# GAT stage: first-column softmax rescale factors from a masked three-column exponential and a narrower lane selector, with the setup of both constants

A Trainium2 kernel in raw Bass, reviewed for correctness before it was run.

## The reference

~~~python
import numpy as np
import jax
import jax.numpy as jnp
def _softmax(x, axis=-1):
    return jax.nn.softmax(x, axis=axis)
def _gelu(x):
    return jax.nn.gelu(x, approximate=True)
def _silu(x):
    return jax.nn.silu(x)
def _sigmoid(x):
    return jax.nn.sigmoid(x)
def _layernorm(x, axis=-1, eps=1e-05):
    m = jnp.mean(x, axis=axis, keepdims=True)
    v = jnp.var(x, axis=axis, keepdims=True)
    return (x - m) / jnp.sqrt(v + eps)
def _scatter_add(tgt, idx, src, axis=0):
    return tgt.at[idx].add(src)
def _segment_sum(src, seg, n):
    return jax.ops.segment_sum(src, seg, n)
kernel_name = 'mk_gnn_preln_d2_gnn_r8_4a5d30'
def setup_inputs(seed: int=0):
    np.random.seed(seed)
    _w = jnp.asarray
    def _rec_inputs():
        import jax
        import jax.numpy as jnp
        _gk = jax.random.key(seed)
        x = -0.000202 + 1 * jax.random.normal(jax.random.fold_in(_gk, 1), (6250, 256), jnp.float32)
        _s = jax.random.randint(jax.random.fold_in(_gk, 2), (50000,), 0, 6250, jnp.int32)
        _d = jax.random.randint(jax.random.fold_in(_gk, 3), (50000,), 0, 6250, jnp.int32)
        _loop = jnp.arange(6250, dtype=jnp.int32)
        src = jnp.concatenate([_s, _d, _loop])
        dst = jnp.concatenate([_d, _s, _loop])
        _o = jnp.argsort(dst, stable=True)
        src = src[_o]
        dst = dst[_o]
        edge_attr_4 = 0.00121237 + 1.00026 * jax.random.normal(jax.random.fold_in(_gk, 12), (106250, 4), jnp.float32)
        edge_attr_8 = jax.random.uniform(jax.random.fold_in(_gk, 13), (106250, 8), jnp.float32, 0.0, 1)
        node_vec1 = jax.random.uniform(jax.random.fold_in(_gk, 14), (6250, 1), jnp.float32, 0.0, 1)
        return (x, src, dst, edge_attr_4, edge_attr_8, node_vec1)
    x, src, dst, edge_attr_4, edge_attr_8, node_vec1 = _rec_inputs()
    def _L0_gnn_setup():
        import jax, jax.numpy as jnp
        import numpy as np
        N = 3125
        E = 50000
        MUL = 64
        NB = 8
        RN = 64
        NUM_NEIGH = 16.0
        INV_SQRT3 = 1.0 / np.sqrt(3.0)
        def _forward(node_input, node_attr, edge_attr, edge_length_embedded, W_sc0, W_sc1, W_lin1_0, W_lin1_1, fc_w0, fc_w1, W_lin2_0, W_lin2_1, edge_src, edge_dst):
            Nn = node_input.shape[0]
            z = node_attr
            x0 = node_input[:, :MUL]
            x1 = node_input[:, MUL:].reshape(Nn, MUL, 3)
            inv_m = 1.0 / np.sqrt(MUL)
            s0 = x0 @ W_sc0 * z * inv_m
            s1 = jnp.einsum('nuc,uv->nvc', x1, W_sc1) * z[:, :, None] * inv_m
            h0 = x0 @ W_lin1_0 * z * inv_m
            h1 = jnp.einsum('nuc,uv->nvc', x1, W_lin1_1) * z[:, :, None] * inv_m
            hid = jax.nn.silu(edge_length_embedded @ fc_w0 / np.sqrt(NB))
            w = hid @ fc_w1 / np.sqrt(RN)
            wA, wB, wC, wD = (w[:, :MUL], w[:, MUL:2 * MUL], w[:, 2 * MUL:3 * MUL], w[:, 3 * MUL:])
            xs0 = h0[edge_src]
            xs1 = h1[edge_src]
            sh0 = edge_attr[:, :1]
            sh1 = edge_attr[:, 1:4]
            midA = wA * xs0 * sh0
            midD = wD * jnp.einsum('euc,ec->eu', xs1, sh1) * INV_SQRT3
            midB = (wB * xs0)[:, :, None] * sh1[:, None, :]
            midC = wC[:, :, None] * xs1 * sh0[:, None, :]
            mid0 = jnp.concatenate([midA, midD], axis=1)
            mid1 = jnp.concatenate([midB, midC], axis=1)
            inv_nb = 1.0 / np.sqrt(NUM_NEIGH)
            y0 = jax.ops.segment_sum(mid0, edge_dst, num_segments=Nn) * inv_nb
            y1 = jax.ops.segment_sum(mid1.reshape(mid1.shape[0], -1), edge_dst, num_segments=Nn).reshape(Nn, 2 * MUL, 3) * inv_nb
            inv_2m = 1.0 / np.sqrt(2 * MUL)
            o0 = y0 @ W_lin2_0 * z * inv_2m
            o1 = jnp.einsum('nuc,uv->nvc', y1, W_lin2_1) * z[:, :, None] * inv_2m
            c_s = np.float32(np.sin(np.pi / 8.0))
            c_x = np.float32(np.cos(np.pi / 8.0))
            out0 = c_s * s0 + c_x * o0
            out1 = c_s * s1 + c_x * o1
            return jnp.concatenate([out0, out1.reshape(Nn, 3 * MUL)], axis=1)
        key = jax.random.key(seed)
        ks = jax.random.split(key, 14)
        f32 = jnp.float32
        return {'node_input': jax.random.normal(ks[0], (N, 4 * MUL), f32), 'node_attr': jnp.ones((N, 1), f32), 'edge_src': jax.random.randint(ks[1], (E,), 0, N, dtype=jnp.int32), 'edge_dst': jax.random.randint(ks[2], (E,), 0, N, dtype=jnp.int32), 'edge_attr': jax.random.normal(ks[3], (E, 4), f32), 'edge_length_embedded': jax.random.uniform(ks[4], (E, NB), f32), 'W_sc0': jax.random.normal(ks[5], (MUL, MUL), f32), 'W_sc1': jax.random.normal(ks[6], (MUL, MUL), f32), 'W_lin1_0': jax.random.normal(ks[7], (MUL, MUL), f32), 'W_lin1_1': jax.random.normal(ks[8], (MUL, MUL), f32), 'fc_w0': jax.random.normal(ks[9], (NB, RN), f32), 'fc_w1': jax.random.normal(ks[10], (RN, 4 * MUL), f32), 'W_lin2_0': jax.random.normal(ks[11], (2 * MUL, MUL), f32), 'W_lin2_1': jax.random.normal(ks[12], (2 * MUL, MUL), f32)}
    _L0_gnn_all = _L0_gnn_setup()
    _L0_gnn_in = {k: v for k, v in _L0_gnn_all.items() if k in ('W_sc0', 'W_sc1', 'W_lin1_0', 'W_lin1_1', 'fc_w0', 'fc_w1', 'W_lin2_0', 'W_lin2_1')}
    del _L0_gnn_all
    def _L1_gnn_setup():
        import jax, jax.numpy as jnp
        import numpy as np
        N_NODES = 1250
        N_EDGES = 40000
        FEA = 256
        HID = 256
        HEADS = 4
        ODIM = HID // HEADS
        NEG_SLOPE = 0.2
        def _gat_layer(x, W, al, ar, b, src, dst):
            n = x.shape[0]
            z = (x @ W).reshape(n, HEADS, ODIM)
            el = jnp.sum(z * al, axis=-1)
            er = jnp.sum(z * ar, axis=-1)
            e = jax.nn.leaky_relu(el[src] + er[dst], negative_slope=NEG_SLOPE)
            e_max = jax.ops.segment_max(e, dst, num_segments=n)
            ex = jnp.exp(e - e_max[dst])
            denom = jax.ops.segment_sum(ex, dst, num_segments=n)
            alpha = ex / denom[dst]
            msg = z[src] * alpha[:, :, None]
            out = jax.ops.segment_sum(msg, dst, num_segments=n)
            out = out + x.reshape(n, HEADS, ODIM)
            out = out + b.reshape(HEADS, ODIM)
            out = jax.nn.elu(out)
            return out.reshape(n, HID)
        key = jax.random.key(seed)
        ks = jax.random.split(key, 12)
        inp = {'features': jax.random.normal(ks[0], (N_NODES, FEA), dtype=jnp.float32), 'src': jax.random.randint(ks[1], (N_EDGES,), 0, N_NODES, dtype=jnp.int32), 'dst': jax.random.randint(ks[2], (N_EDGES,), 0, N_NODES, dtype=jnp.int32), 'W0': jax.random.normal(ks[3], (FEA, HID), dtype=jnp.float32) * (1.0 / np.sqrt(FEA)), 'al0': jax.random.normal(ks[4], (HEADS, ODIM), dtype=jnp.float32) * 0.1, 'ar0': jax.random.normal(ks[5], (HEADS, ODIM), dtype=jnp.float32) * 0.1, 'b0': jnp.zeros((HID,), dtype=jnp.float32), 'W1': jax.random.normal(ks[6], (HID, HID), dtype=jnp.float32) * (1.0 / np.sqrt(HID)), 'al1': jax.random.normal(ks[7], (HEADS, ODIM), dtype=jnp.float32) * 0.1, 'ar1': jax.random.normal(ks[8], (HEADS, ODIM), dtype=jnp.float32) * 0.1, 'b1': jnp.zeros((HID,), dtype=jnp.float32)}
        return inp
    _L1_gnn_all = _L1_gnn_setup()
    _L1_gnn_in = {k: v for k, v in _L1_gnn_all.items() if k in ('W0', 'al0', 'ar0', 'b0', 'W1', 'al1', 'ar1', 'b1')}
    del _L1_gnn_all
    return {'x': x, 'src': src, 'dst': dst, 'edge_attr_4': edge_attr_4, 'edge_attr_8': edge_attr_8, 'node_vec1': node_vec1, 'L0_gnn_W_sc0': _L0_gnn_in['W_sc0'], 'L0_gnn_W_sc1': _L0_gnn_in['W_sc1'], 'L0_gnn_W_lin1_0': _L0_gnn_in['W_lin1_0'], 'L0_gnn_W_lin1_1': _L0_gnn_in['W_lin1_1'], 'L0_gnn_fc_w0': _L0_gnn_in['fc_w0'], 'L0_gnn_fc_w1': _L0_gnn_in['fc_w1'], 'L0_gnn_W_lin2_0': _L0_gnn_in['W_lin2_0'], 'L0_gnn_W_lin2_1': _L0_gnn_in['W_lin2_1'], 'L1_gnn_W0': _L1_gnn_in['W0'], 'L1_gnn_al0': _L1_gnn_in['al0'], 'L1_gnn_ar0': _L1_gnn_in['ar0'], 'L1_gnn_b0': _L1_gnn_in['b0'], 'L1_gnn_W1': _L1_gnn_in['W1'], 'L1_gnn_al1': _L1_gnn_in['al1'], 'L1_gnn_ar1': _L1_gnn_in['ar1'], 'L1_gnn_b1': _L1_gnn_in['b1']}
def reference(x, src, dst, edge_attr_4, edge_attr_8, node_vec1, L0_gnn_W_sc0, L0_gnn_W_sc1, L0_gnn_W_lin1_0, L0_gnn_W_lin1_1, L0_gnn_fc_w0, L0_gnn_fc_w1, L0_gnn_W_lin2_0, L0_gnn_W_lin2_1, L1_gnn_W0, L1_gnn_al0, L1_gnn_ar0, L1_gnn_b0, L1_gnn_W1, L1_gnn_al1, L1_gnn_ar1, L1_gnn_b1):
    import jax
    import jax.numpy as jnp
    def _L0_gnn_ref(node_input, node_attr, edge_src, edge_dst, edge_attr, edge_length_embedded, W_sc0, W_sc1, W_lin1_0, W_lin1_1, fc_w0, fc_w1, W_lin2_0, W_lin2_1):
        import jax, jax.numpy as jnp
        import numpy as np
        N = 3125
        E = 50000
        MUL = 64
        NB = 8
        RN = 64
        NUM_NEIGH = 16.0
        INV_SQRT3 = 1.0 / np.sqrt(3.0)
        def _forward(node_input, node_attr, edge_attr, edge_length_embedded, W_sc0, W_sc1, W_lin1_0, W_lin1_1, fc_w0, fc_w1, W_lin2_0, W_lin2_1, edge_src, edge_dst):
            Nn = node_input.shape[0]
            z = node_attr
            x0 = node_input[:, :MUL]
            x1 = node_input[:, MUL:].reshape(Nn, MUL, 3)
            inv_m = 1.0 / np.sqrt(MUL)
            s0 = x0 @ W_sc0 * z * inv_m
            s1 = jnp.einsum('nuc,uv->nvc', x1, W_sc1) * z[:, :, None] * inv_m
            h0 = x0 @ W_lin1_0 * z * inv_m
            h1 = jnp.einsum('nuc,uv->nvc', x1, W_lin1_1) * z[:, :, None] * inv_m
            hid = jax.nn.silu(edge_length_embedded @ fc_w0 / np.sqrt(NB))
            w = hid @ fc_w1 / np.sqrt(RN)
            wA, wB, wC, wD = (w[:, :MUL], w[:, MUL:2 * MUL], w[:, 2 * MUL:3 * MUL], w[:, 3 * MUL:])
            xs0 = h0[edge_src]
            xs1 = h1[edge_src]
            sh0 = edge_attr[:, :1]
            sh1 = edge_attr[:, 1:4]
            midA = wA * xs0 * sh0
            midD = wD * jnp.einsum('euc,ec->eu', xs1, sh1) * INV_SQRT3
            midB = (wB * xs0)[:, :, None] * sh1[:, None, :]
            midC = wC[:, :, None] * xs1 * sh0[:, None, :]
            mid0 = jnp.concatenate([midA, midD], axis=1)
            mid1 = jnp.concatenate([midB, midC], axis=1)
            inv_nb = 1.0 / np.sqrt(NUM_NEIGH)
            y0 = jax.ops.segment_sum(mid0, edge_dst, num_segments=Nn) * inv_nb
            y1 = jax.ops.segment_sum(mid1.reshape(mid1.shape[0], -1), edge_dst, num_segments=Nn).reshape(Nn, 2 * MUL, 3) * inv_nb
            inv_2m = 1.0 / np.sqrt(2 * MUL)
            o0 = y0 @ W_lin2_0 * z * inv_2m
            o1 = jnp.einsum('nuc,uv->nvc', y1, W_lin2_1) * z[:, :, None] * inv_2m
            c_s = np.float32(np.sin(np.pi / 8.0))
            c_x = np.float32(np.cos(np.pi / 8.0))
            out0 = c_s * s0 + c_x * o0
            out1 = c_s * s1 + c_x * o1
            return jnp.concatenate([out0, out1.reshape(Nn, 3 * MUL)], axis=1)
        return _forward(node_input, node_attr, edge_attr, edge_length_embedded, W_sc0, W_sc1, W_lin1_0, W_lin1_1, fc_w0, fc_w1, W_lin2_0, W_lin2_1, edge_src, edge_dst)
    def _L1_gnn_ref(features, src, dst, W0, al0, ar0, b0, W1, al1, ar1, b1):
        import jax, jax.numpy as jnp
        import numpy as np
        N_NODES = 1250
        N_EDGES = 40000
        FEA = 256
        HID = 256
        HEADS = 4
        ODIM = HID // HEADS
        NEG_SLOPE = 0.2
        def _gat_layer(x, W, al, ar, b, src, dst):
            n = x.shape[0]
            z = (x @ W).reshape(n, HEADS, ODIM)
            el = jnp.sum(z * al, axis=-1)
            er = jnp.sum(z * ar, axis=-1)
            e = jax.nn.leaky_relu(el[src] + er[dst], negative_slope=NEG_SLOPE)
            e_max = jax.ops.segment_max(e, dst, num_segments=n)
            ex = jnp.exp(e - e_max[dst])
            denom = jax.ops.segment_sum(ex, dst, num_segments=n)
            alpha = ex / denom[dst]
            msg = z[src] * alpha[:, :, None]
            out = jax.ops.segment_sum(msg, dst, num_segments=n)
            out = out + x.reshape(n, HEADS, ODIM)
            out = out + b.reshape(HEADS, ODIM)
            out = jax.nn.elu(out)
            return out.reshape(n, HID)
        x = _gat_layer(features, W0, al0, ar0, b0, src, dst)
        x = _gat_layer(x, W1, al1, ar1, b1, src, dst)
        return x
    h = jnp.maximum(_layernorm(x, axis=-1), 0.0)
    x = x + _L0_gnn_ref(h, node_vec1, src, dst, edge_attr_4, edge_attr_8, L0_gnn_W_sc0, L0_gnn_W_sc1, L0_gnn_W_lin1_0, L0_gnn_W_lin1_1, L0_gnn_fc_w0, L0_gnn_fc_w1, L0_gnn_W_lin2_0, L0_gnn_W_lin2_1)
    h = jnp.maximum(_layernorm(x, axis=-1), 0.0)
    x = x + _L1_gnn_ref(h, src, dst, L1_gnn_W0, L1_gnn_al0, L1_gnn_ar0, L1_gnn_b0, L1_gnn_W1, L1_gnn_al1, L1_gnn_ar1, L1_gnn_b1)
    return x
_drawn_inputs = setup_inputs
def setup_inputs(seed=0):
    import zlib
    import numpy as np
    out = dict(_drawn_inputs(seed))
    spreads = {'L1_gnn_b0': (0.0, 0.1), 'L1_gnn_b1': (0.0, 0.1)}
    factors = {}
    for name, (base, spread) in spreads.items():
        noise = np.random.default_rng([zlib.crc32(name.encode()), seed]).standard_normal(out[name].shape)
        drawn = base * np.exp(spread * noise) if base else spread * noise
        out[name] = jnp.asarray(drawn.astype(out[name].dtype))
    for name, factor in factors.items():
        out[name] = (out[name] * factor).astype(out[name].dtype)
    return out
~~~

## The kernel before

This version passed the check below.

Parts that the change does not touch are left out, as marked.

~~~python
from contextlib import ExitStack
import concourse.bass as bass
from concourse import mybir
F32 = mybir.dt.float32
I32 = mybir.dt.int32
ACT = mybir.ActivationFunctionType
ALU = mybir.AluOpType
AX = mybir.AxisListType
P = 128
N = 6250
E = 106250
D = 256
MUL = 64
HEADS = 4
HF = D // HEADS
NBAS = 8
RN = 64
G = 8
GE = G * P
NG = -(-E // GE)
NTILES = NG * G
EP = NG * GE
NW = 128
NB = 4
TW = NW // NB
PB = 2 * P
NPB = 2 * -(-(N + NW) // (2 * PB))
NC = NPB * PB
NT = NC // P
SPARE = NC - NW
QV = 3
VP = -(-(NG + NC // TW + 12) // QV)
VT = QV * VP
QT = VT // 4
REAL = NPB - 1
MIN_QUADS, MAX_QUADS = -(-NG // 4), -(-(NG + N // TW) // 4)
TR = G * HEADS
LANES = HEADS * G
SCRATCH = 9476
ZW = D + 2 * HEADS
LOW = -1.0e38
EPS = 1e-5
INV_M = MUL ** -0.5
C_S = 0.3826834261417389
C_X = 0.9238795042037964
OUT_SCALE = C_X * (2 * MUL) ** -0.5 / 4.0 * RN ** -0.5
INV_SQRT3 = 3.0 ** -0.5
NEG_SLOPE = 0.2
class Mem:
    pass
def allocate(nc, ctx, io):
# ... lines 52 to 54 left out
    def sb(name, shape, dt=F32):
        return ctx.enter_context(nc.sbuf_tensor(name, shape, dt))
    def dram(name, shape, dt=F32):
        return nc.dram_tensor(name, shape, dt, kind="Internal").ap()
# ... lines 59 to 66 left out
    m.steps_f = dram("steps_f", (1, VT))
    m.nodes = sb("nodes", [P, 5 * NC])
    m.scratch = sb("scratch", [P, SCRATCH])
    m.src = sb("src_sb", [P, NTILES], I32)
    m.dst = sb("dst_sb", [P, NTILES], I32)
    m.sh = sb("sh_sb", [P, NTILES * 4])
    m.minus_base = sb("minus_base", [P, VT])
    m.tab = sb("tab", [1, 3 * VT + 1 + 3 * QT], I32)
    m.first = sb("first", [P, NG, NB + 1])
    m.pick_cols = sb("pick_cols", [P, 2 * NW])
    m.quarters = sb("quarters", [P, NB])
    m.drop = sb("drop", [P, TW])
    m.nsteps = sb("nsteps", [1, 2], I32)
    m.nvec = sb("nvec", [P, 3 * NT])
    m.ident = sb("ident", [P, P])
    m.cols = sb("cols", [P, TW])
    m.fc0 = sb("fc0_sb", [2 * NBAS, P])
    m.fc1 = sb("fc1_sb", [P, 4 * MUL])
    m.lin1 = sb("lin1_sb", [P, 2, 4 * MUL])
    m.lin2 = sb("lin2_sb", [P, 2, MUL])
    m.wz = [sb(f"wz{l}", [P, 2, ZW]) for l in range(2)]
    m.bias = [sb(f"bias{l}", [P, 2]) for l in range(2)]
    m.headsel = sb("headsel", [HEADS, 2, P])
    m.eps = sb("eps", [P, 1])
    m.lane_sel = sb("lane_sel", [LANES, 2 * P + HEADS])
    return m
def table_group(m, v):
    return m.tab[0:1, bass.ds(v, 1)]
def table_base(m, v):
    return m.tab[0:1, bass.ds(v + (VT + 1), 1)]
def load_group(eng, m, v):
    return eng.value_load(table_group(m, v), min_val=0, max_val=NG - 1)
def load_base(eng, m, v):
    return eng.value_load(table_base(m, v), min_val=0, max_val=SPARE)
def load_columns(eng, m, v):
    return eng.value_load(m.tab[0:1, bass.ds(v + (2 * VT + 1), 1)], min_val=0, max_val=NW)
def load_block(eng, m, quad):
    return eng.value_load(m.tab[0:1, bass.ds(quad + (3 * VT + 1), 1)], min_val=0, max_val=NPB - 1)
def load_rest(eng, m, last_quad):
    first = eng.value_load(m.tab[0:1, bass.ds(last_quad + (3 * VT + 1 + QT), 1)], min_val=0, max_val=REAL - 1)
    lead = eng.value_load(m.tab[0:1, bass.ds(last_quad + (3 * VT + 1 + 2 * QT), 1)], min_val=1, max_val=MAX_QUADS)
    return first, lead
def load_last_quad(eng, m):
    return eng.value_load(m.nsteps[0:1, 1:2], min_val=MIN_QUADS - 1, max_val=MAX_QUADS - 1)
PAIRS = 2 * D
X_SLOTS = 8
ROW_SLOTS = 3
def pairs_of(t, n):
    return t[n * PB:(n + 1) * PB, :].rearrange("(p t) d -> p (t d)", t=2)
# ... lines 116 to 121 left out
def front_stage(nc, m):
    io = m.io
    V = nc.vector
    with ExitStack() as ctx:
        def sem(name):
            return m.sems.enter_context(nc.semaphore("fr_" + name))
        def ps(name):
            return ctx.enter_context(nc.psum_tensor("fr_" + name, [P, 512], F32))
# ... lines 130 to 183 left out
        (s_bn, s_mv, s_sd, s_rs, s_nm, s_rz, s_h, s_h_pool, s_pT, s_hT, s_pO, s_rows, s_skip) = [
            sem(n) for n in ("bn", "mv", "sd", "rs", "nm", "rz", "h", "h_pool", "pT", "hT", "pO", "rows", "skip")]
        (s_ends, s_edges, s_dstrows, s_lin1, s_nvec, s_w, s_zero, s_blank, s_ident, s_iota, s_lanes, s_heads, s_sel, s_dve, s_pairs,
         s_first, s_places, s_bc, s_tab, s_tabback, s_flags, s_attT, s_att_wT, s_att, s_att_out) = [
            sem(n) for n in ("ends", "edges", "dstrows", "lin1", "nvec", "weights", "zeroed", "blank", "ident", "iota", "lanes",
                             "heads", "sel", "dve", "pairs", "first", "places", "rows_broadcast", "table_stored", "table_loaded",
                             "flags_stored", "attT", "att_wT", "att", "att_out")]
        WEIGHTS = 2 + 2 + 3 + 6 + 6
# ... lines 192 to 194 left out
        def _(sp):
# ... lines 196 to 202 left out
            def first_layer():
                sp.wait_ge(s_zero, 1)
                for c in range(2):
                    for half in range(2):
                        rows = slice(half * MUL, half * MUL + MUL)
                        at = half * MUL
                        scalar_part = c == 0 and half == 0
                        sp.dma_start(m.lin1[rows, c, at:at + MUL],
                                     io["W_lin1_0" if scalar_part else "W_lin1_1"]).then_inc(s_lin1, 16)
# ... lines 212 to 236 left out
            def between(n):
# ... lines 238 to 253 left out
                elif n in (4, 5):
                    l = n - 4
                    weight(m.wz[l][:, :, 0:D], io[f"W{l}"].rearrange("(c p) n -> p c n", p=P))
                    weight(m.bias[l][:, :], io[f"b{l}_t"])
                    for c in range(2):
                        here = slice(c * P, c * P + P)
# ... lines 260 to 285 left out
                between(n)
                store(n)
                if X_SLOTS <= n + 6 < NPB:
                    load(n + 6)
            sp.wait_ge(s_tabback, 64)
            sp.wait_ge(s_flags, 16 * (HEADS + 1))
            sp.wait_ge(s_edges, 48)
            for r in range(ROW_SLOTS):
                sp.wait_ge(st_rows[r], 16 * len(range(r, NPB, ROW_SLOTS)))
            for r in range(X_SLOTS):
                sp.wait_ge(st_skip[r], 16 * len(range(r, NPB, X_SLOTS)))
        @block.gpsimd
        def _(pool):
            def counters():
                nc.gpsimd.iota(iota_i[:, 0:1], [[0, 1]], base=0, channel_multiplier=1)
                nc.gpsimd.iota(m.cols[:], [[1, TW]], base=0, channel_multiplier=0, allow_small_or_imprecise_dtypes=True)
                nc.gpsimd.iota(wide_cols, [[1, NW]], base=0, channel_multiplier=0, allow_small_or_imprecise_dtypes=True)
                nc.gpsimd.iota(gcols, [[1, NG]], base=0, channel_multiplier=0, allow_small_or_imprecise_dtypes=True)
                nc.gpsimd.iota(vcol, [[1, QV]], base=0, channel_multiplier=QV,
                               allow_small_or_imprecise_dtypes=True).then_inc(s_iota, 1)
                nc.gpsimd.memset(runs, LOW).then_inc(s_iota, 1)
            def lanes():
                nc.gpsimd.iota(m.drop[:], [[-1, TW]], base=0, channel_multiplier=1, allow_small_or_imprecise_dtypes=True)
                nc.gpsimd.memset(m.lane_sel[:], 0.0)
                nc.gpsimd.memset(m.headsel[:], 0.0).then_inc(s_lanes, 1)
                pool.wait_ge(s_lanes, 1)
                sel = m.headsel[:, :, :].rearrange("h c (a f) -> h (c a) f", a=2)
                nc.gpsimd.affine_select(out=sel, in_=sel, compare_op=ALU.not_equal, fill=1.0, base=0,
                                        pattern=[[-1, HEADS], [0, HF]], channel_multiplier=1)
                spread = m.lane_sel[:, 0:2 * P].rearrange("r (h f) -> r h f", h=HEADS)
                nc.gpsimd.affine_select(out=spread, in_=spread, compare_op=ALU.not_equal, fill=1.0, base=0,
                                        pattern=[[-G, HEADS], [0, HF]], channel_multiplier=1)
                nc.gpsimd.affine_select(out=m.lane_sel[:, 2 * P:], in_=m.lane_sel[:, 2 * P:], compare_op=ALU.not_equal,
                                        fill=1.0, base=0, pattern=[[-G, HEADS]],
                                        channel_multiplier=1).then_inc(s_lanes, 1)
            def heads():
                nc.gpsimd.memset(head_of, 0.0).then_inc(s_heads, 1)
                pool.wait_ge(s_heads, 1)
                for half in range(2):
                    for c in range(2):
                        at = c * HEADS + 2 * c + half
                        ins = nc.gpsimd.memset(head_of[half * MUL:half * MUL + MUL, at:at + 1], 1.0)
                    ins.then_inc(s_heads, 1)
                    pool.wait_ge(s_heads, half + 2)
            def attention():
                pool.wait_ge(s_w, 16 * WEIGHTS)
                nc.gpsimd.tensor_tensor(
                    att_sel.rearrange("p (a c h) -> p a c h", a=4, c=2),
                    att_col.rearrange("p (a c o) -> p a c o", a=4, o=1).broadcast_to([P, 4, 2, HEADS]),
                    head_of.rearrange("p (o c h) -> p o c h", o=1, c=2).broadcast_to([P, 4, 2, HEADS]),
                    ALU.mult).then_inc(s_sel, 1)
            def zero(n):
                nc.gpsimd.memset(m.nodes[:, n * 4 * PB:(n + 1) * 4 * PB], 0.0)
            def hidden(n):
                u, r = n % 2, n % 4
                x, h = tile(b.x[n % X_SLOTS])[:, 1, :], tile(b.h[u])[:, 1, :]
                pool.wait_ge(s_mv, n + 1)
                nc.gpsimd.tensor_scalar(b.nm[r], b.mv[r][:, 0:1], -1.0, None, ALU.mult).then_inc(s_nm, 1)
                if n >= 2:
                    pool.wait_ge(s_pT, n - 1)
                mean = b.mv[r][:, 2:3]
                nc.gpsimd.tensor_scalar(h[:, 0:MUL], x[:, 0:MUL], mean, 0.0, ALU.subtract, ALU.max)
                nc.gpsimd.tensor_scalar(h[:, MUL:D].rearrange("p (c v) -> p c v", c=3),
                                        x[:, MUL:D].rearrange("p (v c) -> p c v", c=3), mean, 0.0,
                                        ALU.subtract, ALU.max).then_inc(s_h_pool, 1)
            nc.gpsimd.memset(m.ident[:], 0.0).then_inc(s_blank, 1)
            pool.wait_ge(s_blank, 1)
            nc.gpsimd.affine_select(out=m.ident[:], in_=m.ident[:], compare_op=ALU.not_equal, fill=1.0, base=0,
                                    pattern=[[-1, P]], channel_multiplier=1).then_inc(s_ident, 1)
            counters()
            for n in range(NPB + 0):
# ... lines 357 to 367 left out
        def _(pe):
            def pair_scales():
                pe.wait_ge(s_ident, 1)
                pe.wait_ge(s_nvec, 16)
                for t in range(2):
                    for half in range(2):
                        ins = nc.tensor.matmul(ps_rows[half * MUL:half * MUL + MUL, t * NPB:(t + 1) * NPB],
                                               m.ident[:, t::2], m.nvec[:, half:NT:2], start=True, stop=True,
                                               skip_group_check=True)
                ins.then_inc(s_pairs, 1)
            def first_places():
                pe.wait_ge(s_dve, FIRST_DONE)
                nc.tensor.matmul(ps_first[:, 0:NB * NG], ones_lhs, first_f, start=True, stop=True).then_inc(s_first, 1)
            def table_rows():
                pe.wait_ge(s_dve, ROWS_DONE)
                nc.tensor.matmul(ps_rows[:, 0:3 * NG], ones_lhs, rows3, start=True, stop=True).then_inc(s_bc, 1)
            def att_transposes(l):
                if l == 0:
# ... lines 386 to 395 left out
            def att_terms(l):
# ... lines 397 to 399 left out
                for o in range(2):
                    for c in range(2):
                        at = (2 * l + o) * 2 * HEADS
                        out = ps_rows[:, at:at + 2 * HEADS].rearrange("p (k h) -> p k h", k=2)
                        ins = nc.tensor.matmul(out, wT[:, c * D + o * P:c * D + (o + 1) * P], terms[:, l, :, c, :],
                                               start=(c == 0), stop=(c == 1), skip_group_check=True)
                ins.then_inc(s_att, 1)
            def transposes(n):
# ... lines 408 to 414 left out
            def products(n):
# ... lines 416 to 419 left out
                for t in range(2):
                    if n >= 2:
                        pe.wait_ge(s_rows, 2 * (n - 2) + t + 1)
                    for c in range(2):
                        out = pO[u][t][:, :].rearrange("p (k f) -> p k f", k=2)[:, :, c * P:(c + 1) * P]
                        ins = nc.tensor.matmul(out, b.hT[u][:, c * PB + t * P:c * PB + (t + 1) * P],
                                               m.lin1[:, c, :], start=(c == 0), stop=True, skip_group_check=True)
                    ins.then_inc(s_pO, 1)
            pair_scales()
# ... lines 429 to 442 left out
        def _(dve):
# ... lines 444 to 515 left out
            def table():
                dve.wait_ge(s_bc, 1)
                cnt, group, base, width, at, low, neg = [step[:, k * QV:(k + 1) * QV] for k in range(7)]
                both = step[:, 2 * QV:4 * QV].rearrange("v (k q) -> v k q", k=2)
                over_q = [VP, QV, NG]
# ... lines 521 to 609 left out
        def _(act):
            def deviation(n):
                r = n % 4
                act.wait_ge(s_mv, n + 1)
                var = b.mv[r].rearrange("p (t k) -> p t k", k=2)[:, :, 1]
                nc.scalar.activation(b.sd[r], var, ACT.Sqrt, bias=m.eps[:, 0:1]).then_inc(s_sd, 1)
            def hidden(n):
                x, h = tile(b.x[n % X_SLOTS])[:, 0, :], tile(b.h[n % 2])[:, 0, :]
# ... lines 618 to 621 left out
                nc.scalar.activation(h[:, MUL:D].rearrange("p (c v) -> p c v", c=3),
                                     x[:, MUL:D].rearrange("p (v c) -> p c v", c=3), ACT.Relu, bias=b.nm[n % 4]).then_inc(s_h, 1)
            def copy_hT(n):
                act.wait_ge(s_pT, n + 1)
# ... lines 626 to 667 left out
FIRST_DONE = 3
ROWS_DONE = FIRST_DONE + 11
TABLE_DONE = ROWS_DONE + 3 + 3 + 10
FLAGS_DONE = TABLE_DONE + 2
# ... lines 672 to 677 left out
STAGED = G + NB + 1
# ... lines 679 to 699 left out
def conv_stage(nc, m):
    V = nc.vector
    UNIT = 4
    BLOCKS = 8
    with ExitStack() as ctx:
        def sem(name):
            return m.sems.enter_context(nc.semaphore("ce_" + name))
# ... lines 707 to 738 left out
        ps_w = [ctx.enter_context(nc.psum_tensor(f"ce_w{q}", [P, UNIT, 4, MUL], F32)) for q in range(2)]
        ps_hid = ctx.enter_context(nc.psum_tensor("ce_hid", [P, GE // 2], F32))
        ps_part = ctx.enter_context(nc.psum_tensor("ce_part", [P, BLOCKS * MUL], F32))
        ps_sum = ctx.enter_context(nc.psum_tensor("ce_sum", [P, 4, NW], F32))
        ps_node = ctx.enter_context(nc.psum_tensor("ce_node", [P, 512], F32))
# ... lines 744 to 820 left out
        def _(act):
# ... lines 822 to 829 left out
            def deviation_of(k, b=node):
                act.wait_ge(s_mv, k + 1)
                var = b.mv.rearrange("p (t k) -> p t k", k=2)[:, :, 1]
                nc.scalar.activation(b.sd, var, ACT.Sqrt, bias=m.eps[:, 0:1]).then_inc(s_sd, 1)
            def hidden_state(k, b=node):
                act.wait_ge(s_nm, k + 1)
# ... lines 836 to 905 left out
        def _(pe):
            last_quad = load_last_quad(pe, m)
            def hidden(v):
                pe.wait_ge(ea8_in, v * 16 + 16)
                nc.tensor.matmul(ps_hid[:, :], m.fc0[:, :], ea8, start=True, stop=True).then_inc(hid_ps, 1)
            def weights(v, u, q):
                if q == 0:
# ... lines 913 to 1019 left out
        def _(dve):
# ... lines 1021 to 1048 left out
            def add_window(v):
                base = load_base(dve, m, v)
                dve.wait_ge(summed, v + 2)
                dve.wait_ge(added, v + 2)
                cols = m.nodes[:, 0:4 * NC].rearrange("p (c n) -> p c n", c=4)[:, :, bass.ds(base, NW)]
                V.tensor_tensor(cols, cols, ps_sum[:, :, :], ALU.add).then_inc(added, 1)
            def take_sums(n, k, windows, b=node):
                if b is node:
# ... lines 1057 to 1115 left out
            dve.sem_inc(msg_ready, UNIT)
            V.memset(ps_sum[:], 0.0).then_inc(added, 1)
            one_hots(0, 0)
            node_picks(0, 0)
# ... lines 1120 to 1133 left out
def gat_stage(nc, m, layer):
    V = nc.vector
    with ExitStack() as ctx:
        def sem(name):
            return m.sems.enter_context(nc.semaphore(f"ge{layer}_" + name))
        def sb(name, shape, dt=F32):
            return ctx.enter_context(nc.sbuf_tensor(f"ge{layer}_" + name, shape, dt))
        def ps(name, shape):
            return ctx.enter_context(nc.psum_tensor(f"ge{layer}_" + name, shape, F32))
# ... lines 1143 to 1159 left out
        staged = [scratch(STAGED) for r in range(4)]
        rel = scratch(G)
        idx = [scratch(G).bitcast(I32) for r in range(4)]
        erw = [scratch(HEADS) for r in range(4)]
        er4 = scratch(NB * HEADS)
        sums = scratch(D + HEADS)
        seg = [scratch(P + 1, LANES) for u in range(2)]
        run = [scratch(2 * LANES + 1, 1) for u in range(2)]
        BACK = P - 1 + LANES
        ends = scratch(BACK + P, LANES)
        finals = scratch(2 * LANES, LANES)
        state = scratch(3 * LANES, LANES)
        starts = scratch(3 * LANES, LANES)
        carry = [scratch(HEADS, 1) for u in range(2)]
        top = scratch(P, LANES)
        raw = scratch(TR)
        score = [scratch(LANES) for u in range(2)]
        diff = [scratch(LANES) for u in range(2)]
        node = Mem()
        node.x, node.h, node.hT, node.skip = [part(2 * PB) for _ in range(4)]
        node.rows = part(2 * ZW)
        node.den = part(PB, HEADS)
        node.zero = part(1)
        fd = [sb(f"fd{u}", [LANES, 1]) for u in range(2)]
        fac = [sb(f"fac{u}", [LANES, 1]) for u in range(2)]
        ps_eT = ps("eT", [LANES, 512])
        ps_hotT = ps("hotT", [P, 512])
        ps_er = ps("er", [P, 512])
        ps_node = ps("node", [P, 512])
        ps_runs = ps("runs", [P, 512])
        ps_part = ps("part", [P, 512])
        ps_sum = [ps(f"sum{u}", [P, 512]) for u in range(2)]
        second = Mem()
        second.x, second.h, second.hT, second.skip = [zg[0][:, i * 2 * PB:(i + 1) * 2 * PB] for i in range(4)]
        second.rows = zg[1][:, 0:2 * ZW]
        second.den = zg[1][0:HEADS, 2 * ZW:2 * ZW + PB]
        node.ps, second.ps = ps_node, ps_er
        node.tables, second.tables = [ps_node, ps_hotT], [ps_er, ps_runs]
        FAC = 3 * NW
        eT = ps_eT[:, 0:P]
        ps_max = ps_runs[:, 256:256 + LANES]
        ps_er4 = ps_hotT[:, 2 * P:2 * P + HEADS]
        (x_in, skip_in, s_max, s_den, s_pR, s_t, s_v, s_neg, s_ex, s_em, s_hT, s_pT, s_pZ, s_rows, st_hT, st_rows) = [
            sem("node_" + n) for n in ("x_in", "skip_in", "max", "den", "pR", "t", "v", "neg", "ex", "em", "hT", "pT", "pZ",
                                       "rows", "st_hT", "st_rows")]
        ROWS = 2 if layer == 0 else 1
        er_in = [sem(f"er_in{r}") for r in range(4)]
        seg_in = [sem(f"seg_in{u}") for u in range(2)]
        got = [sem(f"gathered{r}") for r in range(4)]
        (sp_done, pe_go, idx_ready, staged_ready, pool_go, rel_ready, hot_ready, pick_ready, hotT_ps, hotT_ready, er4_ps, er4_ready,
         er_ready, raw_ready, score_ready, eT_ready, ends_ready, finals_ready, carried, back_ready, state_ready, kept, placed, init_ready, fwd_ready,
         max_ready, fd_ready, maxT_ready, diff_ready, ex_ready, rows_scaled, rows_act_ready, half_summed, part_summed, sums_ready, scaled,
         summed, added) = [
            sem(n) for n in ("sp_done", "pe_go", "idx_ready", "staged_ready", "pool_go", "rel_ready", "hot_ready", "pick_ready",
                             "hotT_ps", "hotT_ready", "er4_ps", "er4_ready", "er_ready", "raw_ready", "score_ready",
                             "eT_ready", "ends_ready", "finals_ready", "carried", "back_ready", "state_ready", "kept", "placed", "init_ready",
                             "fwd_ready",
                             "max_ready", "fd_ready", "maxT_ready", "diff_ready", "ex_ready", "rows_scaled", "rows_act_ready",
                             "half_summed", "part_summed", "sums_ready", "scaled", "summed", "added")]
        block = ctx.enter_context(nc.Block())
# ... lines 1220 to 1226 left out
        def head_rows(r, k, h):
            at = k * ZW + h * HF
            return zg[r][:, at:at + HF]
        @block.sync
        def _(sp):
            last_quad = load_last_quad(sp, m)
            def load_er(v, r):
                base = load_base(sp, m, v)
                sp.dma_start(erw[r], m.z_rows[layer][bass.ds(base, NW), D + HEADS:ZW]).then_inc(er_in[r], 16)
            def load_seg(v, u):
                g = load_group(sp, m, v)
# ... lines 1238 to 1305 left out
        def _(act):
# ... lines 1307 to 1310 left out
            def exponential(k, b=node):
                act.wait_ge(s_v, k + 1)
                nc.scalar.activation(b.h, b.x, ACT.Relu, scale=-1.0).then_inc(s_neg, 1)
                act.wait_ge(s_neg, k + 1)
                nc.scalar.activation(b.h, b.h, ACT.Exp, scale=-1.0).then_inc(s_ex, 1)
                act.wait_ge(s_ex, k + 1)
                nc.scalar.activation(b.ps[:, :], b.h, ACT.Copy, bias=-1.0).then_inc(s_em, 1)
            def rows(k, t):
                act.wait_ge(s_pZ, k * 2 + (t + 1))
                if t == 0:
                    act.wait_ge(st_rows, k * 16 + 16)
                nc.scalar.copy(node.rows[:, t * ZW:(t + 1) * ZW], ps_node[:, 0:ZW]).then_inc(s_rows, 1)
            def last_rows(k, t, b):
                act.wait_ge(s_pZ, k * 2 + (t + 1))
                if t == 0 and b is node:
                    act.wait_ge(st_rows, k * 16 + 16)
                nc.scalar.copy(b.rows[:, t * ZW:(t + 1) * ZW], b.tables[t][:, 0:ZW]).then_inc(s_rows, 1)
            groups = [stage_sources(nc, act, m, r, idx[r], idx_ready) for r in range(4)]
            for r in range(4):
                stage_places(nc, act, m, r, groups[r], staged[r], columns[r], staged_ready)
            for v in range(2):
                copy_hotT(v)
            def exponentials(v, r, u):
                act.wait_ge(diff_ready, v + 1)
                nc.scalar.activation(numerators(r), lanes(diff[u]), ACT.Exp).then_inc(ex_ready, 1)
                nc.scalar.activation(fac[u][:, :], fd[u][:, :], ACT.Exp).then_inc(ex_ready, 1)
            def scale_odd_rows(v, r):
                act.wait_ge(ex_ready, v * 2 + 2)
                for k in range(1, G, 2):
                    for h in range(HEADS):
                        at = k * ZW + D + h
                        ins = nc.scalar.activation(head_rows(r, k, h), head_rows(r, k, h), ACT.Copy,
                                                   scale=zg[r][:, at:at + 1])
                ins.then_inc(rows_act_ready, 1)
            exponentials(0, 0, 0)
            scale_odd_rows(0, 0)
            def step(quad, r, ahead):
                v = quad * 4 + r
                u = r % 2
                if ahead >= 2:
                    copy_hotT(v + 2)
                if ahead >= 1:
                    exponentials(v + 1, (r + 1) % 4, 1 - u)
                act.wait_ge(part_summed, v + 5)
                act.wait_ge(summed, v + 1)
                nc.scalar.copy(sums, ps_part[:, 0:D + HEADS]).then_inc(sums_ready, 1)
                if ahead >= 1:
                    scale_odd_rows(v + 1, (r + 1) % 4)
                if ahead >= 4:
                    group = stage_sources(nc, act, m, v + 4, idx[r], idx_ready)
# ... lines 1361 to 1369 left out
            with act.Fori(first, REAL, 2) as n:
# ... lines 1371 to 1373 left out
                if layer == 0:
                    for t in range(2):
                        last_rows(k, t, node)
                    for t in range(2):
                        last_rows(k + 1, t, second)
        @block.gpsimd
        def _(pool):
            last_quad = load_last_quad(pool, m)
            def step(quad, r, ahead):
                v = quad * 4 + r
                pool.wait_ge(idx_ready, v + 1).then_inc(pool_go, 1)
                for q, released in ((0, half_summed), (1, part_summed)):
                    pool.wait_ge(released, v + 1).then_inc(pool_go, 1)
                    for k in range(q, G, 2):
                        nc.gpsimd.indirect_dma_start(
                            zg[r][:, k * ZW:(k + 1) * ZW], None, m.z_rows[layer],
                            bass.IndirectOffsetOnAxis(ap=idx[r][:, k:k + 1], axis=0)).then_inc(got[r], 16)
# ... lines 1391 to 1393 left out
        def _(pe):
# ... lines 1395 to 1397 left out
                for q in range(2):
                    ins = nc.tensor.transpose(ps_hotT[:, q * P:(q + 1) * P], hot[r][:, q * P:(q + 1) * P], m.ident[:])
                ins.then_inc(hotT_ps, 1)
            def block_er(v, r, loaded):
                pe.wait_ge(hot_ready, v + 1)
                pe.wait_ge(hotT_ready, v + 1)
                pe.wait_ge(er_in[r], loaded)
                nc.tensor.matmul(ps_er4, selT, erw[r], start=True, stop=True).then_inc(er4_ps, 1)
            def spread_er(v):
                pe.wait_ge(hotT_ready, v + 2)
                W = NB * HEADS
                for q in range(2):
                    ins = nc.tensor.matmul(ps_er[:, q * W:(q + 1) * W], hotT[:, q * P:(q + 1) * P], er4,
                                           start=(q == 0), stop=True, skip_group_check=True)
                ins.then_inc(er_ready, 1)
            def transpose_scores(v, u):
                pe.wait_ge(score_ready, v + 1).then_inc(pe_go, 1)
                nc.tensor.transpose(eT, score[u], m.ident[:]).then_inc(eT_ready, 1)
            def transpose_max(v):
                pe.wait_ge(max_ready, v + 1).then_inc(pe_go, 1)
                nc.tensor.transpose(ps_max, top, m.ident[0:LANES, 0:LANES]).then_inc(maxT_ready, 1)
            def factors(v, u):
                pe.wait_ge(ex_ready, v * 2 + 2)
                pe.wait_ge(added, v + 1)
                for c in range(2):
                    nc.tensor.matmul(ps_sum[u][:, FAC + c:FAC + c + 1], m.lane_sel[:, c * P:(c + 1) * P], fac[u][:, :],
                                     start=(c == 0), stop=True, skip_group_check=True)
                nc.tensor.matmul(ps_sum[u][0:HEADS, FAC + 2:FAC + 3], m.lane_sel[:, 2 * P:], fac[u][:, :],
                                 start=False, stop=True, skip_group_check=True)
            def tile_sums(v, r, q):
                if q == 0:
                    pe.wait_ge(rows_scaled, v + 1)
                    pe.wait_ge(sums_ready, v + 1)
                else:
                    pe.wait_ge(rows_act_ready, v + 1)
                for j in range(NB):
                    k = 2 * j + q
                    ins = nc.tensor.matmul(ps_part[j * TW:(j + 1) * TW, 0:D + HEADS], one_hot(r, k),
                                           zg[r][:, k * ZW:k * ZW + D + HEADS], start=(q == 0), stop=(q == 1),
                                           skip_group_check=True)
                return ins
            def window_sums(v, u):
                pe.wait_ge(sums_ready, v + 2)
                pe.wait_ge(pick_ready, v + 1)
                for c in range(2):
                    nc.tensor.matmul(ps_sum[u][:, c * NW:(c + 1) * NW], sums[:, c * P:(c + 1) * P], pick[u],
                                     start=False, stop=True, skip_group_check=True)
                nc.tensor.matmul(ps_sum[u][0:HEADS, 2 * NW:3 * NW], sums[:, D:D + HEADS], pick[u],
                                 start=False, stop=True, skip_group_check=True).then_inc(summed, 1)
            def spread(k, b=node):
                pe.wait_ge(s_den, k + 1)
                if b is node:
                    pe.wait_ge(s_rows, k * ROWS + ROWS)
                for c in range(2):
                    ins = nc.tensor.matmul(b.ps[:, c * PB:(c + 1) * PB], m.headsel[:, c, :], b.den,
                                           start=(c == 0), stop=True, skip_group_check=True)
                ins.then_inc(s_pR, 1)
            def table(k, t):
# ... lines 1456 to 1489 left out
            def step(quad, r, ahead):
# ... lines 1491 to 1501 left out
                if r == 0:
                    spread(quad)
                if ahead >= 2:
                    transpose_scores(v + 2, u)
# ... lines 1506 to 1514 left out
            with pe.Fori(first, REAL, 2) as n:
                k = n + lead
                spread(k)
                spread(k + 1, second)
                if layer == 0:
                    for t in range(2):
# ... lines 1521 to 1527 left out
        def _(dve):
# ... lines 1529 to 1559 left out
            def within_tiles(v, u, loaded):
                dve.wait_ge(eT_ready, v + 1)
                dve.wait_ge(seg_in[u], loaded)
                V.tensor_tensor_scan(ends[:, 0:P], seg[u][:, 0:P], eT, LOW, ALU.add, ALU.max)
                V.tensor_tensor_scan(ends[:, BACK + P - 1:BACK - 1:-1], seg[u][:, P:0:-1], eT[:, ::-1], LOW, ALU.add, ALU.max
                                     ).then_inc(ends_ready, 1)
            def over_tiles(v, u):
# ... lines 1567 to 1571 left out
                V.tensor_tensor_scan(state[0:1, 3 * LANES - 2:2 * LANES - 1:-1], run[u][:, 2 * LANES - 1:LANES:-1],
                                     finals[0:1, 2 * LANES - 1:LANES:-1], LOW, ALU.add, ALU.max).then_inc(back_ready, 1)
                dve.wait_ge(carried, v + 1)
                V.tensor_tensor_scan(state[0:1, 1:LANES + 1], run[u][:, 0:LANES], finals[0:1, 0:LANES], LOW, ALU.add, ALU.max
                                     ).then_inc(state_ready, 1)
                dve.wait_ge(state_ready, v + 1)
                V.tensor_copy(carry[1 - u], state[0:1, G:LANES + 1:G]).then_inc(kept, 1)
                dve.wait_ge(back_ready, v + 1)
                V.memset(state[0:1, 2 * LANES + G - 1:3 * LANES - 1:G], LOW)
                dve.wait_ge(kept, v + 1)
                V.tensor_copy(state[0:1, 0:LANES:G], carry[u]).then_inc(placed, 1)
                dve.wait_ge(placed, v + 1)
                V.transpose(starts, state).then_inc(init_ready, 1)
            def into_tiles(v, u):
# ... lines 1586 to 1590 left out
                dve.wait_ge(max_ready, v + 1)
                V.scalar_tensor_tensor(fd[u][:, :], starts[:, 0:1], seg[u][:, 0:1], top[:, 0:1],
                                       ALU.add, ALU.subtract).then_inc(fd_ready, 1)
            def maximum(v, u, loaded):
# ... lines 1595 to 1600 left out
            def scale_rows(r, first, last):
                by_tile = zg[r].rearrange("p (k w) -> p k w", w=ZW)[:, first:last:2]
                rows = by_tile[:, :, 0:D].rearrange("p k (h f) -> p k h f", h=HEADS)
                by = by_tile[:, :, D:D + HEADS].rearrange("p k (h o) -> p k h o", o=1)
                return V.tensor_tensor(rows, rows, by.broadcast_to([P, len(range(first, last, 2)), HEADS, HF]), ALU.mult)
            def scale_even_rows(v, r):
                dve.wait_ge(ex_ready, v * 2 + 1)
                scale_rows(r, 0, NB)
                scale_rows(r, NB, G).then_inc(rows_scaled, 1)
            def scale_first(v, u, base):
                dve.wait_ge(summed, v + 2)
                dve.wait_ge(added, v + 2)
                first = cols[:, :, bass.ds(base, 1)]
                V.tensor_tensor(first, first, ps_sum[u][:, FAC:FAC + 2].rearrange("p (c o) -> p c o", o=1), ALU.mult)
                V.tensor_tensor(den[:, bass.ds(base, 1)], den[:, bass.ds(base, 1)], ps_sum[u][0:HEADS, FAC + 2:FAC + 3],
                                ALU.mult).then_inc(scaled, 1)
            def add_window(v, u, base):
                dve.wait_ge(scaled, v + 2)
                window = cols[:, :, bass.ds(base, NW)]
                V.tensor_tensor(window, window, ps_sum[u][:, 0:2 * NW].rearrange("p (c n) -> p c n", c=2), ALU.add)
                dwin = den[:, bass.ds(base, NW)]
                V.tensor_tensor(dwin, dwin, ps_sum[u][0:HEADS, 2 * NW:3 * NW], ALU.add).then_inc(added, 1)
            def denominators(n, k, windows, b=node):
                if b is node:
# ... lines 1625 to 1629 left out
            def node_state(n, k, loaded, b=node):
# ... lines 1631 to 1635 left out
                for c in range(2):
                    ins = V.scalar_tensor_tensor(x[:, c, :], x[:, c, :], m.bias[layer][:, c:c + 1], t[:, c, :],
                                                 ALU.add, ALU.add)
                ins.then_inc(s_v, 1)
# ... lines 1640 to 1655 left out
            dve.sem_inc(s_pR, 1)
            V.memset(ps_sum[1][:], 0.0).then_inc(added, 1)
            V.memset(ends, 0.0)
            V.memset(state, LOW)
# ... lines 1660 to 1740 left out
def kernel(**inputs):
# ... lines 1742 to 1744 left out
    a = {k: np.ascontiguousarray(v) for k, v in inputs.items()}
    def padded(rows, n, fill=0):
        out = np.full((n,) + rows.shape[1:], fill, rows.dtype)
        out[:rows.shape[0]] = rows
# ... lines 1749 to 1771 left out
    io = {k: nc.dram_tensor(k, v.shape, mybir.dt.from_np(v.dtype), kind="ExternalInput").ap() for k, v in arrays.items()}
    io["out"] = nc.dram_tensor("out", (NC, D), F32, kind="ExternalOutput").ap()
# ... lines 1774 to 1777 left out
~~~

## The change

The change removes one tiny matmul per step from the GAT stage. The ScalarEngine now writes the rescale factor into three columns: one keeps only the lanes of heads 0 and 1, one only those of heads 2 and 3, and one keeps all lanes. It does this by adding a 0/LOW mask inside the exponential, with the exponent passed as the bias. A single matmul against a 128-column selector then produces both feature halves of the factor, and a second matmul produces the per-head factor. The selector and mask are built once on GpSimd in the front stage.

~~~diff
--- before.py
+++ after.py
@@ -87,9 +87,10 @@
     m.wz = [sb(f"wz{l}", [P, 2, ZW]) for l in range(2)]
     m.bias = [sb(f"bias{l}", [P, 2]) for l in range(2)]
     m.headsel = sb("headsel", [HEADS, 2, P])
     m.eps = sb("eps", [P, 1])
-    m.lane_sel = sb("lane_sel", [LANES, 2 * P + HEADS])
+    m.lane_sel = sb("lane_sel", [LANES, P + HEADS])
+    m.fac_mask = sb("fac_mask", [LANES, 3])
     return m
 def table_group(m, v):
     return m.tab[0:1, bass.ds(v, 1)]
 def table_base(m, v):
@@ -306,19 +307,26 @@
                 nc.gpsimd.memset(runs, LOW).then_inc(s_iota, 1)
             def lanes():
                 nc.gpsimd.iota(m.drop[:], [[-1, TW]], base=0, channel_multiplier=1, allow_small_or_imprecise_dtypes=True)
                 nc.gpsimd.memset(m.lane_sel[:], 0.0)
+                nc.gpsimd.memset(m.fac_mask[:], 0.0)
                 nc.gpsimd.memset(m.headsel[:], 0.0).then_inc(s_lanes, 1)
                 pool.wait_ge(s_lanes, 1)
                 sel = m.headsel[:, :, :].rearrange("h c (a f) -> h (c a) f", a=2)
                 nc.gpsimd.affine_select(out=sel, in_=sel, compare_op=ALU.not_equal, fill=1.0, base=0,
                                         pattern=[[-1, HEADS], [0, HF]], channel_multiplier=1)
-                spread = m.lane_sel[:, 0:2 * P].rearrange("r (h f) -> r h f", h=HEADS)
-                nc.gpsimd.affine_select(out=spread, in_=spread, compare_op=ALU.not_equal, fill=1.0, base=0,
-                                        pattern=[[-G, HEADS], [0, HF]], channel_multiplier=1)
-                nc.gpsimd.affine_select(out=m.lane_sel[:, 2 * P:], in_=m.lane_sel[:, 2 * P:], compare_op=ALU.not_equal,
-                                        fill=1.0, base=0, pattern=[[-G, HEADS]],
-                                        channel_multiplier=1).then_inc(s_lanes, 1)
+                EACH = LANES // HEADS
+                spread = m.lane_sel[:, 0:P].rearrange("r (a f) -> r a f", a=2)
+                for c in range(2):
+                    nc.gpsimd.affine_select(out=spread, in_=spread, compare_op=ALU.not_equal, fill=1.0, base=-2 * EACH * c,
+                                            pattern=[[-EACH, 2], [0, HF]], channel_multiplier=1)
+                nc.gpsimd.affine_select(out=m.lane_sel[:, P:], in_=m.lane_sel[:, P:], compare_op=ALU.not_equal,
+                                        fill=1.0, base=0, pattern=[[-EACH, HEADS]], channel_multiplier=1)
+                half = m.fac_mask[:, 0:2]
+                nc.gpsimd.affine_select(out=half, in_=half, compare_op=ALU.is_ge, fill=LOW, base=0,
+                                        pattern=[[-2 * EACH, 2]], channel_multiplier=1)
+                nc.gpsimd.affine_select(out=half, in_=half, compare_op=ALU.is_ge, fill=LOW, base=2 * EACH - 1,
+                                        pattern=[[2 * EACH, 2]], channel_multiplier=-1).then_inc(s_lanes, 1)
             def heads():
                 nc.gpsimd.memset(head_of, 0.0).then_inc(s_heads, 1)
                 pool.wait_ge(s_heads, 1)
                 for half in range(2):
@@ -1180,9 +1188,9 @@
         node.rows = part(2 * ZW)
         node.den = part(PB, HEADS)
         node.zero = part(1)
         fd = [sb(f"fd{u}", [LANES, 1]) for u in range(2)]
-        fac = [sb(f"fac{u}", [LANES, 1]) for u in range(2)]
+        fac = [sb(f"fac{u}", [LANES, 3]) for u in range(2)]
         ps_eT = ps("eT", [LANES, 512])
         ps_hotT = ps("hotT", [P, 512])
         ps_er = ps("er", [P, 512])
         ps_node = ps("node", [P, 512])
@@ -1332,9 +1340,9 @@
                 copy_hotT(v)
             def exponentials(v, r, u):
                 act.wait_ge(diff_ready, v + 1)
                 nc.scalar.activation(numerators(r), lanes(diff[u]), ACT.Exp).then_inc(ex_ready, 1)
-                nc.scalar.activation(fac[u][:, :], fd[u][:, :], ACT.Exp).then_inc(ex_ready, 1)
+                nc.scalar.activation(fac[u][:, :], m.fac_mask[:, :], ACT.Exp, bias=fd[u][:, 0:1]).then_inc(ex_ready, 1)
             def scale_odd_rows(v, r):
                 act.wait_ge(ex_ready, v * 2 + 2)
                 for k in range(1, G, 2):
                     for h in range(HEADS):
@@ -1418,12 +1426,11 @@
                 nc.tensor.transpose(ps_max, top, m.ident[0:LANES, 0:LANES]).then_inc(maxT_ready, 1)
             def factors(v, u):
                 pe.wait_ge(ex_ready, v * 2 + 2)
                 pe.wait_ge(added, v + 1)
-                for c in range(2):
-                    nc.tensor.matmul(ps_sum[u][:, FAC + c:FAC + c + 1], m.lane_sel[:, c * P:(c + 1) * P], fac[u][:, :],
-                                     start=(c == 0), stop=True, skip_group_check=True)
-                nc.tensor.matmul(ps_sum[u][0:HEADS, FAC + 2:FAC + 3], m.lane_sel[:, 2 * P:], fac[u][:, :],
+                nc.tensor.matmul(ps_sum[u][:, FAC:FAC + 2], m.lane_sel[:, 0:P], fac[u][:, 0:2],
+                                 start=True, stop=True, skip_group_check=True)
+                nc.tensor.matmul(ps_sum[u][0:HEADS, FAC + 2:FAC + 3], m.lane_sel[:, P:], fac[u][:, 2:3],
                                  start=False, stop=True, skip_group_check=True)
             def tile_sums(v, r, q):
                 if q == 0:
                     pe.wait_ge(rows_scaled, v + 1)
~~~

## The check

The check is the build for the chip, then a run in the instruction-level simulator with its race detector on. The run must end, and the outputs must be finite and agree with the reference within bounds. The ways it can end:

A. it passes
B. a data race: two accesses to the same memory (SBUF, PSUM or DRAM) that nothing orders, a PSUM bank conflict among them
C. a semaphore race: a wait that different increments can meet, or an increment or clear that is not ordered with a wait and can change what the wait sees
D. deadlock or hang: instructions wait on each other for ever, whether the build finds the cycle, the simulator stops, or the run times out
E. NaN or inf turns up in an output or on the way
F. wrong values: finite, but they differ from the reference by more than the check allows
G. a read of memory that was never written or still holds another tile's data, or an access out of bounds
H. the build refuses the kernel: no space, an operand or instruction that the hardware rules do not allow, or a check of the builder such as low-precision accumulation
I. the chip stops the program with an error

## The review, before the run

**Selector and mask values.** `EACH = 32/4 = 8`. The first select on `spread` puts 1 where `r - 8a == 0`, and the second where `r - 8a - 16 == 0`. So `lane_sel[r, a*64+f]` is 1 at r = 8a and r = 8a+16. `fac_mask[:, c]` keeps 0 where r >= 16c and r <= 16c+15, and holds LOW elsewhere. Column 2 stays 0 from the memset. The product for feature row a*64+f and column c is then `fac[8a+16c]`, which is head 2c+a, as before. `lane_sel[:, P:]` still picks lane 8h for the denominators. Values are right.

**Numerics.** `fd = starts + seg - top`. At its lowest, `starts` is a LOW carry and `seg` is LOW, giving about -2e38. The mask takes that to about -3e38, inside fp32's 3.4e38, and exp gives 0. `top[:, 0]` should already include `starts + seg`, so fd is at most 0 and exp cannot overflow. A zero factor times a selector entry is finite.

**PSUM.** `FAC = 384`, so the columns written are 384 to 386 of a 512-column bank. The first matmul covers 128 partitions with `start=True`, so it clears the written-bits of all four quadrants. The `[0:HEADS]` matmul and `window_sums` use `start=False` on other columns and therefore overwrite, as before. `scale_first` reads the same columns after `summed`.

**Semaphores in the step loop.** `ex_ready` still rises by two per step, and `factors` waits for `v * 2 + 2`. `fd` is now read as a bias in the same instruction slot, behind `diff_ready`. `fac[u]` keeps its double buffer and its release path. No count changes.

**Shapes and space.** `fac` is [32, 3], and its slices 0:2 and 2:3 give N = 2 and N = 1. The selector shrinks by 128 columns, more than the mask and wider `fac` add. All three mask columns are written by the memset before use. No shown code uses the old `2 * P` offset.

**Front-stage setup on GpSimd, the least trusted place.** `s_lanes` still ends at 2. The `pool.wait_ge(s_lanes, 1)` after the headsel memset covers the earlier memsets of `lane_sel` and `fac_mask`. After that wait there is no other until the end of `lanes()`.

Before the change, the three `affine_select` calls after that wait worked on disjoint regions: `headsel`, columns 0:2P and columns 2P:. Now two pairs work in place on the same bytes. The loop `for c in range(2)` issues `affine_select(out=spread, in_=spread, ...)` twice. The second reads and rewrites all 128 columns that the first writes. The two selects on `half` do the same to `fac_mask[:, 0:2]`. Neither first select carries a `then_inc`, and no wait stands between the members of a pair.

The rest of the kernel treats program order on one engine as insufficient for such a pair. On Pool itself, the memset of `m.ident` increments `s_blank` and Pool waits on it before its in-place select. `head_of` is zeroed, signalled and awaited before the ones are written. ScalarE waits on `s_neg` between its in-place steps, and VectorE waits on `scaled` and `state_ready`, which it raises itself.

What could save it is the Trainium skill's GPSIMD Engine Reference. It says each Q7 core runs its own 16 partitions in sequence and warns only of reads across cores. These selects stay within a partition, so silicon would probably give the right bytes. A detector that asks for a semaphore between same-engine write and read would still report it. The existing Pool self-waits suggest that this detector does.

**Cross-stage use.** ScalarE now reads a Pool-written constant in the GAT stage. The whole convolution stage and the block boundaries lie between, as they did for `lane_sel` on TensorE.

Chances: A 0.25, B 0.66, C 0.01, D 0.01, E 0.02, F 0.02, G 0.01, H 0.02, I 0.00.

Forecast: B

## The result

The version failed with a data race.

~~~text
RaceCondition: Single-core race (core 0)
READ(lane_sel) without proper synchronization with prior op WRITE(lane_sel) which is Pool instruction #26, but this READ is only synchronized with Pool instructions through #24.
Prior Instruction I-300 :  PL TensorScalarAffineSelect out=[dt.float32@lane_sel_set:[[132, 32], [1, 128]]] in=[R[Pool_val_1065353216_301], dt.float32@lane_sel_set:[[132, 32], [1, 128]]] base=0 pattern=[[-8, 2], [0, 64]] channel_multiplier=1 compare_op=AluOpType.not_equal fill_value=nan 
Current Instruction I-303 :  PL TensorScalarAffineSelect out=[dt.float32@lane_sel_set:[[132, 32], [1, 128]]] in=[R[Pool_val_1065353216_304], dt.float32@lane_sel_set:[[132, 32], [1, 128]]] base=-16 pattern=[[-8, 2], [0, 64]] channel_multiplier=1 compare_op=AluOpType.not_equal fill_value=nan 
~~~

## The repair

A later version passed the same check. Against the failing version:

~~~diff
--- before.py
+++ after.py
@@ -310,28 +310,30 @@
                 nc.gpsimd.memset(m.lane_sel[:], 0.0)
                 nc.gpsimd.memset(m.fac_mask[:], 0.0)
                 nc.gpsimd.memset(m.headsel[:], 0.0).then_inc(s_lanes, 1)
                 pool.wait_ge(s_lanes, 1)
                 sel = m.headsel[:, :, :].rearrange("h c (a f) -> h (c a) f", a=2)
                 nc.gpsimd.affine_select(out=sel, in_=sel, compare_op=ALU.not_equal, fill=1.0, base=0,
                                         pattern=[[-1, HEADS], [0, HF]], channel_multiplier=1)
                 EACH = LANES // HEADS
                 spread = m.lane_sel[:, 0:P].rearrange("r (a f) -> r a f", a=2)
-                for c in range(2):
-                    nc.gpsimd.affine_select(out=spread, in_=spread, compare_op=ALU.not_equal, fill=1.0, base=-2 * EACH * c,
-                                            pattern=[[-EACH, 2], [0, HF]], channel_multiplier=1)
+                half = m.fac_mask[:, 0:2]
+                nc.gpsimd.affine_select(out=spread, in_=spread, compare_op=ALU.not_equal, fill=1.0, base=0,
+                                        pattern=[[-EACH, 2], [0, HF]], channel_multiplier=1)
+                nc.gpsimd.affine_select(out=half, in_=half, compare_op=ALU.is_ge, fill=LOW, base=0,
+                                        pattern=[[-2 * EACH, 2]], channel_multiplier=1).then_inc(s_lanes, 1)
+                pool.wait_ge(s_lanes, 2)
+                nc.gpsimd.affine_select(out=spread, in_=spread, compare_op=ALU.not_equal, fill=1.0, base=-2 * EACH,
+                                        pattern=[[-EACH, 2], [0, HF]], channel_multiplier=1)
+                nc.gpsimd.affine_select(out=half, in_=half, compare_op=ALU.is_ge, fill=LOW, base=2 * EACH - 1,
+                                        pattern=[[2 * EACH, 2]], channel_multiplier=-1)
                 nc.gpsimd.affine_select(out=m.lane_sel[:, P:], in_=m.lane_sel[:, P:], compare_op=ALU.not_equal,
-                                        fill=1.0, base=0, pattern=[[-EACH, HEADS]], channel_multiplier=1)
-                half = m.fac_mask[:, 0:2]
-                nc.gpsimd.affine_select(out=half, in_=half, compare_op=ALU.is_ge, fill=LOW, base=0,
-                                        pattern=[[-2 * EACH, 2]], channel_multiplier=1)
-                nc.gpsimd.affine_select(out=half, in_=half, compare_op=ALU.is_ge, fill=LOW, base=2 * EACH - 1,
-                                        pattern=[[2 * EACH, 2]], channel_multiplier=-1).then_inc(s_lanes, 1)
+                                        fill=1.0, base=0, pattern=[[-EACH, HEADS]], channel_multiplier=1).then_inc(s_lanes, 1)
             def heads():
                 nc.gpsimd.memset(head_of, 0.0).then_inc(s_heads, 1)
                 pool.wait_ge(s_heads, 1)
                 for half in range(2):
                     for c in range(2):
                         at = c * HEADS + 2 * c + half
                         ins = nc.gpsimd.memset(head_of[half * MUL:half * MUL + MUL, at:at + 1], 1.0)
                     ins.then_inc(s_heads, 1)
                     pool.wait_ge(s_heads, half + 2)
~~~

## Why

The fault is in `lanes()`, in the set-up of the new selector. The loop `for c in range(2):` issues `nc.gpsimd.affine_select(out=spread, in_=spread, ...)` twice over the same view, `m.lane_sel[:, 0:P]`. Each call reads and rewrites all 128 columns on 32 partitions. The second call must see the ones that the first placed, because the final selector is the union of both. No increment or wait stands between the two.

The numbers in the message fit the code. The last completion that Pool waits for is that of `nc.gpsimd.memset(m.headsel[:], 0.0).then_inc(s_lanes, 1)`, through `pool.wait_ge(s_lanes, 1)`. If that memset is Pool instruction #24, the select on `sel` is #25 and the first select on `spread` is #26. The message says that the READ is "only synchronized with Pool instructions through #24" and that the prior WRITE is #26.

The two instructions are told apart by their bases. I-300 has base=0, which is the trip c = 0. I-303 has base=-16, which is `-2 * EACH * c` with `EACH` = 8 and c = 1. Both name the same block, [[132, 32], [1, 128]]. The first operand in each, `Pool_val_1065353216`, is the bit pattern of fp32 1.0, the intended fill. The printed `fill_value=nan` has no part in the complaint.

The old code needed no second wait. Its selects after `pool.wait_ge(s_lanes, 1)` touched `m.headsel`, columns `0:2 * P` and columns `2 * P:` of `m.lane_sel`. These are three disjoint regions.

The failing version holds a second pair of the same form: the two selects with `out=half, in_=half` on `m.fac_mask[:, 0:2]`. They too have no wait between them. The run ended at the first report, so an error on that pair alone is not run.

The repair splits the work into two rounds. The first round is the select on `spread` with base 0, then the select on `half` with base 0, which now ends in `.then_inc(s_lanes, 1)`. The line `pool.wait_ge(s_lanes, 2)` follows, then the second select of each pair. The one increment covers both first selects, since the check counts synchronisation through an engine's instruction number. The headsel memset's increment had already covered the two memsets before it in the same way. The wait orders the two accesses by a completion (for `spread`, that of the select on `half` issued after it), so this is a cure and not a way round the check.

Unrolling the `c` loop and moving `half = m.fac_mask[:, 0:2]` upwards only make the interleaving possible. The select on `m.lane_sel[:, P:]` touches columns 128 to 131, outside the race. It moves to the end and carries the closing increment.

`s_lanes` now ends at 3 instead of 2. In the lines shown, only Pool waits on it, and the repaired version passed. The fills, bases and patterns are unchanged, as are the three-column exponential and the merged matmul in the failing version's change. They passed once the order was added, so the arithmetic of the change was sound.

## On a chip

Harm on a chip looks unlikely but is not settled, and no chip run is shown. The Trainium skill's GPSIMD Engine Reference says that each Q7 core serves its own 16 partitions and begins the next instruction after finishing its share, and it warns only of reads across cores; both selects stay within their partitions. It does not say whether a core's writes have landed in SBUF before its own next read, which is what would make the unguarded pair safe.

## The review in hindsight

The review forecast B and named the pair that the tool reported. The deciding step was to list the regions touched after `pool.wait_ge(s_lanes, 1)` before and after the change: three disjoint ones before, two overlapping in-place pairs now. It then noted that "Neither first select carries a `then_inc`". It also drew the checker's rule from the kernel itself, from the waits on `s_blank` and `s_heads` that separate a Pool memset from the Pool write after it.

Its trace of the selector and mask values held as well, since the repaired version keeps those values and passed. The second pair it listed, on `fac_mask`, was not reported before the run ended, but the repair orders it too. There is no real flaw to name.

## What to carry to other kernels

When one in-place operation over a constant becomes two, or becomes a loop, list which bytes each instruction reads and writes after the last wait on that engine. A Pool instruction that reads what an earlier Pool instruction wrote needs a completion increment and a wait, or an explicit drain, between them for this race detector, even when program order is fixed and the arithmetic is right. Set-up code deserves the same count as the main loop. Where several such pairs of compute instructions exist on one engine, the first members can be grouped: here one increment on the last of them and one wait before the second members satisfied the detector. This does not carry over to DMAs in general, which need not complete in issue order.
